# A change to a kernel

A Trainium2 kernel in raw Bass. Each change is traced through the code before it is run; then its result is given, and at the end why.

## The inputs

From the reference program:

~~~python
kernel_name = 'mk_prb_d1_jaxref_r8_ff5d57'
_drawn_inputs = setup_inputs
def setup_inputs(seed: int=0):
    np.random.seed(seed)
    _w = jnp.asarray
    def _L0_attn_setup():
        import jax, jax.numpy as jnp
        import numpy as np
        N_HEAD = 16
        N_EMBD = 128
        CHUNK = 64
        ROPE_BASE = 10000.0
        def _rope_tables(head_dim, chunk_size, dtype):
            inv_freq = 1.0 / ROPE_BASE ** (jnp.arange(0, head_dim, 2, dtype=jnp.float32) / head_dim)
            t = jnp.arange(chunk_size, dtype=jnp.float32)
            freqs = jnp.outer(t, inv_freq)
            return (jnp.cos(freqs).astype(dtype), jnp.sin(freqs).astype(dtype))
        def _apply_rope(x, cos, sin):
            d = x.shape[-1] // 2
            x1, x2 = (x[..., :d], x[..., d:])
            c = cos[None, None, :, None, :]
            s = sin[None, None, :, None, :]
            return jnp.concatenate([x1 * c + x2 * s, -x1 * s + x2 * c], axis=-1)
        key = jax.random.key(seed)
        k1, k2, k3 = jax.random.split(key, 3)
        B, T, C = (4, 512, N_EMBD)
        x = jax.random.normal(k1, (B, T, C), dtype=jnp.float32)
        w_attn = jax.random.normal(k2, (3 * C, C), dtype=jnp.float32) / np.sqrt(C)
        w_proj = jax.random.normal(k3, (C, C), dtype=jnp.float32) / np.sqrt(C)
        return {'x': x, 'w_attn': w_attn, 'w_proj': w_proj}
    _L0_attn_in = _L0_attn_setup()
    def _L0_ffn_setup():
        import jax, jax.numpy as jnp
        import numpy as np
        from jax import lax
        D = 128
        E = 8
        F = 512
        TOP_K = 2
        key = jax.random.key(seed)
        ks = jax.random.split(key, 8)
        s = 0.02
        return {'x': jax.random.normal(ks[0], (4, 256, D), dtype=jnp.float32), 'gate_w': jax.random.normal(ks[1], (D, E), dtype=jnp.float32) * s, 'gate_b': jnp.zeros((E,), dtype=jnp.float32), 'w1': jax.random.normal(ks[2], (E, D, F), dtype=jnp.float32) * s, 'b1': jnp.zeros((E, F), dtype=jnp.float32), 'w2': jax.random.normal(ks[3], (E, F, D), dtype=jnp.float32) * s, 'b2': jnp.zeros((E, D), dtype=jnp.float32)}
    _L0_ffn_in = _L0_ffn_setup()
    _d = {'L0_attn_x': _L0_attn_in['x'], 'L0_attn_w_attn': _L0_attn_in['w_attn'], 'L0_attn_w_proj': _L0_attn_in['w_proj'], 'L0_ffn_gate_w': _L0_ffn_in['gate_w'], 'L0_ffn_gate_b': _L0_ffn_in['gate_b'], 'L0_ffn_w1': _L0_ffn_in['w1'], 'L0_ffn_b1': _L0_ffn_in['b1'], 'L0_ffn_w2': _L0_ffn_in['w2'], 'L0_ffn_b2': _L0_ffn_in['b2']}
    _x0 = _d['L0_attn_x']
    _d['L0_attn_x'] = jax.random.normal(jax.random.fold_in(jax.random.key(seed), 1), (2, 2048, 128), dtype=_x0.dtype)
    del _x0
    return _d
def setup_inputs(seed=0):
    import zlib
    import numpy as np
    out = dict(_drawn_inputs(seed))
    spreads = {'L0_ffn_gate_b': (0.0, 0.1), 'L0_ffn_b1': (0.0, 0.492), 'L0_ffn_b2': (0.0, 0.1)}
    factors = {}
    for name, (base, spread) in spreads.items():
        noise = np.random.default_rng([zlib.crc32(name.encode()), seed]).standard_normal(out[name].shape)
        drawn = base * np.exp(spread * noise) if base else spread * noise
        out[name] = jnp.asarray(drawn.astype(out[name].dtype))
    for name, factor in factors.items():
        out[name] = (out[name] * factor).astype(out[name].dtype)
    return out
~~~

## The kernel

This version passes the check below. Parts that the changes do not touch are left out, as marked.

~~~python
from contextlib import ExitStack
import numpy as np
import concourse.bass as bass
from concourse import mybir
F32 = mybir.dt.float32
I32 = mybir.dt.int32
ALU = mybir.AluOpType
ACT = mybir.ActivationFunctionType
AX = mybir.AxisListType
P = 128
BATCH, SEQ, C = 2, 2048, 128
TOKENS = BATCH * SEQ
TILES = TOKENS // P
HALF = TILES // 2
HEADS, CHUNK = 16, 64
HD = C // HEADS
NJ, NG = 4, 4
GRP = NJ * HD
DIAG = 2 * GRP + HD
SWAP = [i // HD * HD + (i + HD // 2) % HD for i in range(GRP)]
SCALE = 1.0 / float(np.sqrt(HD))
ROPE_BASE = 10000.0
EPS = 1e-5
E, F, TOP_K = 8, 512, 2
FC = F // P
SLOT_TILES = TOKENS * TOP_K // P + E
SLOTS = SLOT_TILES * P
FAR = -3.0e38
K_ID, K_COS, K_SIN, K_MASK = 0, P, P + CHUNK, P + 2 * CHUNK
K_TRI = K_MASK + NJ
K_ONE = K_TRI + P
K_E8 = K_ONE + P
K_STEP = K_E8 + E
K_START = K_STEP + TILES
K_ALL = K_START + SLOT_TILES
W_B1, W_2, W_B2 = F, F + FC, F + FC + FC * C
W_ALL = W_B2 + C
# ... lines 38 to 54 left out
def build(nc, x, w_attn, w_proj, gate_w, gate_b, w1, b1, w2, b2, consts, out):
    with ExitStack() as ctx:
        def sb(name, shape, dt=F32):
            return ctx.enter_context(nc.sbuf_tensor("sb_" + name, shape, dt))
        def sem(name):
            return ctx.enter_context(nc.semaphore(name))
        xg_dram = nc.dram_tensor("slot_rows", [SLOTS, C], F32).ap()
        yg_dram = nc.dram_tensor("slot_results", [SLOTS, C], F32).ap()
        kc = sb("consts", [P, K_ALL])
        acc = sb("acc", [P, TILES, C])
# ... lines 65 to 87 left out
        both = sb("both", [P, E, TILES])
# ... lines 89 to 102 left out
        wt = sb("wt", [P, 2, TILES])
# ... lines 104 to 113 left out
        sm = sb("sm", [P, NJ * NG])
        rc = sb("rc", [P, NJ * NG])
        rexp = sb("rexp", [P, NG, NJ, HD])
        rT = sb("rT", [P, P])
        yT = sb("yT", [P, 2, P])
# ... lines 119 to 122 left out
        ys = sb("ys", [P, 4, P])
        got = [xn, sb("got", [P, TILES, C])]
        qk_ps = ctx.enter_context(nc.psum_tensor("qk_ps", [P, 4, P], F32))
        v_ps = ctx.enter_context(nc.psum_tensor("v_ps", [P, 4, P], F32))
        s_ps = ctx.enter_context(nc.psum_tensor("s_ps", [P, NJ * NG, CHUNK], F32))
        t_ps = ctx.enter_context(nc.psum_tensor("t_ps", [P, 8, P], F32))
        y_ps = ctx.enter_context(nc.psum_tensor("y_ps", [P, 4, P], F32))
        m_ps = ctx.enter_context(nc.psum_tensor("m_ps", [P, 4, P], F32))
        x_in = [sem(f"x_in{i}") for i in range(4)]
        consts_in, wraw_in, gate_in, wall_in = sem("consts_in"), sem("wraw_in"), sem("gate_in"), sem("wall_in")
        fills, wgate_ready, wT_done, wT_copied, table_ready = (
            sem("fills"), sem("wgate_ready"), sem("wT_done"), sem("wT_copied"), sem("table_ready"))
        stats_done, mv_done, power_ready, var_ready, rstd_ready, mshift_ready = (
            sem("stats_done"), sem("mv_done"), sem("power_ready"), sem("var_ready"), sem("rstd_ready"),
            sem("mshift_ready"))
        xn_ready, xnT_done, xnT_ready, lg_done, lg_ready = (
            sem("xn_ready"), sem("xnT_done"), sem("xnT_ready"), sem("lg_done"), sem("lg_ready"))
        route, counted, gap_ready, gap_exp, pos_ready, wt_ready, eid_ready = (
            sem("route"), sem("counted"), sem("gap_ready"), sem("gap_exp"), sem("pos_ready"), sem("wt_ready"),
            sem("eid_ready"))
        zeroed, scattered = sem("zeroed"), sem("scattered")
        qk_done, sines_done, prod_done, sw_done, rot_done, qm_ready, kz_ready, xv_ready = (
            sem("qk_done"), sem("sines_done"), sem("prod_done"), sem("sw_done"), sem("rot_done"), sem("qm_ready"), sem("kz_ready"), sem("xv_ready"))
        v_done, vbd_ready, s_done, max_done, sub_done, exp_done = (
            sem("v_done"), sem("vbd_ready"), sem("s_done"), sem("max_done"), sem("sub_done"), sem("exp_done"))
        sum_done, rc_done, rexp_ready, rT_done, rT_ready = (
            sem("sum_done"), sem("rc_done"), sem("rexp_ready"), sem("rT_done"), sem("rT_ready"))
        t_done, pT_ready, y_done, yT_ready, o_done, acc_done = (
            sem("t_done"), sem("pT_ready"), sem("y_done"), sem("yT_ready"), sem("o_done"), sem("acc_done"))
        xs_in = [sem(f"xs_in{b}") for b in range(2)]
        xsT_done, xsT_ready, wl_ready = sem("xsT_done"), sem("xsT_ready"), sem("wl_ready")
        h_done, hT_ready, yy_done, ys_ready = (
            sem("h_done"), sem("hT_ready"), sem("yy_done"), sem("ys_ready"))
        ys_out = [sem(f"ys_out{b}") for b in range(2)]
        gathered = [sem(f"gathered{b}") for b in range(2)]
        part_done, tile_done, out_done = sem("part_done"), sem("tile_done"), sem("out_done")
        lg_ps = y_ps[:, :, :].rearrange("p a c -> p (a c)")
        XPART = TILES // 4
        PAIR = 16 * 2 * TOP_K
        def at(n, k):
            return isinstance(n, int) and n == k
        def steady(eng, step, first, end, unroll):
            assert (end - first) % unroll == 0
            with eng.Fori(0, (end - first) // unroll, 1) as i:
                for b in range(unroll):
                    step(i * unroll + (first + b), (first + b) % RING, lambda s: True)
        def tail(step, end, first, count):
            for n in range(first, first + count):
                step(n, n % RING, lambda s, n=n: n - s < end)
        def everything(eng, attention, experts, second_attention, between):
            for k in range(HEAD):
                attention(k, k % RING, lambda s: k - s >= 0)
                between(k)
            steady(eng, attention, HEAD, HALF, 2)
            for k in range(LAG):
                tail(attention, HALF, HALF + k, 1)
                experts(k, k % RING, lambda s: k - s >= 0)
            for k in range(LAG, EXPERTS_HEAD):
                experts(k, k % RING, lambda s: True)
            steady(eng, experts, EXPERTS_HEAD, SLOT_TILES - RING, RING)
            tail(experts, SLOT_TILES, SLOT_TILES - RING, RING)
            for k in range(EXPERTS_LAG):
                tail(experts, SLOT_TILES, SLOT_TILES + k, 1)
                second_attention(HALF + k, (HALF + k) % RING, lambda s: k - s >= 0)
            for k in range(EXPERTS_LAG, HEAD):
                second_attention(HALF + k, (HALF + k) % RING, lambda s: k - s >= 0)
            steady(eng, second_attention, HALF + HEAD, TILES, 2)
            tail(second_attention, TILES, TILES, LAG)
        def wait_from(eng, semaphore, value):
            if not isinstance(value, int) or value > 0:
                eng.wait_ge(semaphore, value)
        RING = 4
        LAG, EXPERTS_LAG = 4, 2
        HEAD, EXPERTS_HEAD = 6, 8
        block = ctx.enter_context(nc.Block())
        @block.sync
        def _(sp):
            x_t = x.rearrange("b (t p) c -> p (b t) c", p=P)
            out_t = out.rearrange("b (t p) c -> p (b t) c", p=P)
            def load_x(i):
                sp.dma_start(acc[:, i * XPART:(i + 1) * XPART, :], x_t[:, i * XPART:(i + 1) * XPART, :]).then_inc(x_in[i], 16)
            load_x(0)
            sp.dma_start(kc[:, :], consts).then_inc(consts_in, 16)
            load_x(1)
            load_x(2)
            sp.wait_ge(wgate_ready, 1)
            sp.dma_start(wgate[:, 0:E], gate_w).then_inc(gate_in, 16)
            sp.dma_start(gbias[:, :], gate_b.rearrange("(a e) -> a e", a=1).partition_broadcast(P)
                         .rearrange("p a e -> p (a e)")).then_inc(gate_in, 16)
            load_x(3)
            sp.dma_start(raw[:, 0:3, :], w_attn.rearrange("(s o) c -> o s c", s=3)).then_inc(wraw_in, 16)
            sp.dma_start(raw[:, 3, :], w_proj).then_inc(wraw_in, 16)
            sp.dma_start(raw[0:E * FC, 4, :], b1.rearrange("e (f p) -> (e f) p", p=P)).then_inc(wraw_in, 16)
            sp.wait_ge(fills, 1)
            sp.dma_start(xg_dram.rearrange("(t p) c -> p t c", p=P),
                         zeros[:, :].rearrange("p (a c) -> p a c", a=1).to_broadcast([P, SLOT_TILES, C])).then_inc(zeroed, 16)
            sp.dma_start(wall[:, :, 0:F], w1.rearrange("e c f -> c e f")).then_inc(wall_in, 16)
            for e in range(E):
                sp.dma_start(wall[:, e, W_2:W_B2].rearrange("p (k d) -> p k d", k=FC),
                             w2[e].rearrange("(k p) d -> p k d", p=P)).then_inc(wall_in, 16)
            sp.dma_start(wall[:, :, W_B2:W_ALL], b2.rearrange("(a e) d -> a e d", a=1).partition_broadcast(P)
                         .rearrange("p a e d -> p (a e) d")).then_inc(wall_in, 16)
            xg_t = xg_dram.rearrange("(t p) c -> p t c", p=P)
            yg_t = yg_dram.rearrange("(t p) c -> p t c", p=P)
            def load_slots(m, b):
                sp.dma_start(xs[:, 2 * b:2 * b + 2, :], xg_t[:, bass.ds(m * 2, 2), :]).then_inc(xs_in[b], 16)
            def store_slots(m, b):
                sp.wait_ge(ys_ready, m * 2 + 2)
                sp.dma_start(yg_t[:, bass.ds(m * 2, 2), :], ys[:, 2 * b:2 * b + 2, :]).then_inc(ys_out[b], 16)
            sp.wait_ge(scattered, 16 * TOP_K * TILES)
            for m in range(2):
                load_slots(m, m)
            with sp.Fori(0, SLOT_TILES // 4 - 1, 1) as i:
                for b in range(2):
                    sp.wait_ge(xsT_done, i * 4 + (2 * b + 2))
                    load_slots(i * 2 + (b + 2), b)
                    store_slots(i * 2 + b, b)
            for m in range(SLOT_TILES // 2 - 2, SLOT_TILES // 2):
                store_slots(m, m % 2)
            with sp.Fori(0, TILES // 2, 1) as i:
                sp.wait_ge(tile_done, i * 2 + 2)
                sp.dma_start(out_t[:, bass.ds(i * 2, 2), :], acc[:, bass.ds(i * 2, 2), :]).then_inc(out_done, 16)
            sp.wait_ge(out_done, 16 * (TILES // 2))
        @block.gpsimd
        def _(pool):
            pool.memset(power[:, :], -0.5).then_inc(power_ready, 1)
            pool.wait_ge(power_ready, 1)
            for i in range(4):
                ts = slice(i * XPART, (i + 1) * XPART)
                pool.wait_ge(var_ready, i + 1)
                pool.tensor_tensor(rstd[:, ts], var[:, ts], power[:, ts], ALU.pow).then_inc(rstd_ready, 1)
                pool.wait_ge(rstd_ready, i + 1)
                pool.tensor_tensor(mshift[:, ts], nmean[:, ts], rstd[:, ts], ALU.mult).then_inc(mshift_ready, 1)
            pool.wait_ge(pos_ready, 1)
            pool.wait_ge(zeroed, 16)
            pool.wait_ge(xn_ready, TILES)
            for t in range(TILES):
                for k in range(TOP_K):
                    pool.indirect_dma_start(xg_dram, bass.IndirectOffsetOnAxis(ap=pos[:, k, t:t + 1], axis=0),
                                            xn[:, t, :], None).then_inc(scattered, 16)
            for b in range(2):
                pool.wait_ge(ys_out[b], 16 * (SLOT_TILES // 4))
            pool.wait_ge(scattered, 16 * TOP_K * TILES)
            for t in range(TILES):
                m = t // 2
                if t % 2 == 0 and m >= 2:
                    pool.wait_ge(gathered[m % 2], PAIR * (m // 2))
                for k in range(TOP_K):
                    pool.indirect_dma_start(got[k][:, t, :], None, yg_dram,
                                            bass.IndirectOffsetOnAxis(ap=pos[:, k, t:t + 1], axis=0)).then_inc(gathered[m % 2], 16)
        @block.tensor
        def _(pe):
# ... lines 275 to 292 left out
            for s in range(4):
                pe.transpose(s_ps[:, 2 * s:2 * s + 2, :], raw[:, s, :], ident)
            pe.transpose(m_ps[:, 0, 0:E * FC], raw[0:E * FC, 4, :], kc[0:E * FC, K_ID:K_ID + E * FC]).then_inc(wT_done, 1)
            def route_counts(k):
                if k == 2:
                    pe.wait_ge(route, ROUTE_BOTH)
                    pe.matmul(y_ps[:, 0:2, :], kc[:, K_TRI:K_TRI + P], both[:, :, :], start=True, stop=True)
                    pe.matmul(y_ps[:, 2:4, :], kc[:, K_ONE:K_ONE + P], both[:, :, :], start=True, stop=True).then_inc(counted, 1)
                    pe.wait_ge(route, ROUTE_READ)
            def attention(n, b, has):
                b, a = b % 2, 1 - b % 2
                if has(0):
                    wait_from(pe, prod_done, n)
                    for s in range(2):
                        mm = pe.matmul(qk_ps[:, s, :], wqk[:, s, :], xnT[:, bass.ds(n * P, P)], start=True, stop=True)
                    mm.then_inc(qk_done, 1)
                if has(1):
                    pe.wait_ge(qm_ready, n)
                    pe.wait_ge(kz_ready, n)
                    wait_from(pe, sub_done, n - 1)
                    for c in range(2):
                        cs = slice(CHUNK * c, CHUNK * (c + 1))
                        for j in range(NJ):
                            mm = pe.matmul(s_ps[cs, NG * j:NG * (j + 1), :], qm[:, a, j, cs], kz[:, a, :, cs],
                                           start=True, stop=True)
                    mm.then_inc(s_done, 1)
                if has(2):
                    pe.wait_ge(xv_ready, n - 1)
                    wait_from(pe, vbd_ready, n - 2)
                    for c in range(2):
                        mm = pe.matmul(v_ps[:, c, :], xv[:, b, c, :, :].rearrange("p r t -> p (r t)"), wv[:, :],
                                       start=True, stop=True)
                    mm.then_inc(v_done, 1)
                    pe.wait_ge(exp_done, n - 1)
                    wait_from(pe, pT_ready, n - 2)
                    for s in range(8):
                        mm = pe.transpose(t_ps[:, s, :], pr[:, b, 2 * s:2 * s + 2, :].rearrange("p h k -> p (h k)"), ident)
                    mm.then_inc(t_done, 1)
                if has(3):
                    pe.wait_ge(rexp_ready, n - 2)
                    wait_from(pe, rT_ready, n - 3)
                    wait_from(pe, acc_done, n - 4)
                    pe.transpose(m_ps[:, 0, :], rexp[:, :, :, :].rearrange("p g j d -> p (g j d)"), ident).then_inc(rT_done, 1)
                    pe.wait_ge(pT_ready, n - 2)
                    pe.wait_ge(vbd_ready, n - 2)
                    wait_from(pe, yT_ready, n - 3)
                    for g in range(2):
                        for c in range(2):
                            for j in range(NJ):
                                mm = pe.matmul(y_ps[CHUNK * g:CHUNK * (g + 1), c, :], vbd[:, a, c, g, 2 * GRP * j:2 * GRP * (j + 1)],
                                               pT[:, a, 2 * j + g, :], start=(j == 0), stop=(j == NJ - 1))
                    mm.then_inc(y_done, 1)
                if has(4):
                    pe.wait_ge(yT_ready, n - 3)
                    pe.wait_ge(rT_ready, n - 2 if has(3) else n - 3)
                    if not has(3):
                        pe.wait_ge(acc_done, n - 4)
                    pe.matmul(m_ps[:, 1, :], yT[:, b, :], wp[:, :], start=True, stop=True).then_inc(o_done, 1)
            def experts(n, b, has):
                u, b, a = b, b % 2, 1 - b % 2
                if has(0):
                    pe.wait_ge(xs_in[u // 2], (n - u) * 4 + 16)
                    wait_from(pe, xsT_ready, n)
                    pe.transpose(qk_ps[:, 0, :], xs[:, u, :], ident).then_inc(xsT_done, 1)
                if has(1):
                    pe.wait_ge(xsT_ready, n)
                    pe.wait_ge(wl_ready, n)
                    wait_from(pe, hT_ready, n - 2)
                    for f in range(FC):
                        mm = pe.matmul(s_ps[:, 8 * a + 2 * f:8 * a + 2 * f + 2, :], wl[:, (u - 1) % RING, f * P:(f + 1) * P], xsT[:, a, :],
                                       start=True, stop=True)
                    mm.then_inc(h_done, 1)
                if has(2):
                    pe.wait_ge(hT_ready, n - 1)
                    wait_from(pe, ys_ready, n - 2)
                    for f in range(FC):
                        mm = pe.matmul(v_ps[:, 0, :], hT[:, b, f, :], wl[:, (u - 2) % RING, W_2 + f * C:W_2 + (f + 1) * C],
                                       start=(f == 0), stop=(f == FC - 1))
                    mm.then_inc(yy_done, 1)
            def first_attention(n, b, has):
                if at(n, 0):
                    pe.wait_ge(wT_copied, WT_COPIES)
                attention(n, b, has)
            def experts_between(n, b, has):
                if at(n, 0):
                    pe.wait_ge(prod_done, HALF)
                if at(n, 1):
                    pe.wait_ge(sub_done, HALF)
                if at(n, 2):
                    pe.wait_ge(vbd_ready, HALF)
                experts(n, b, has)
            def second_attention(n, b, has):
                if at(n, HALF):
                    pe.wait_ge(xsT_ready, SLOT_TILES)
                if at(n, HALF + 1):
                    pe.wait_ge(hT_ready, SLOT_TILES)
                if at(n, HALF + 2):
                    pe.wait_ge(ys_ready, SLOT_TILES)
                attention(n, b, has)
            everything(pe, first_attention, experts_between, second_attention, route_counts)
        @block.scalar
        def _(act):
            for t in range(TILES):
                act.wait_ge(mshift_ready, t // XPART + 1)
                act.activation(xn[:, t, :], acc[:, t, :], ACT.Identity, bias=mshift[:, t:t + 1],
                               scale=rstd[:, t:t + 1]).then_inc(xn_ready, 1)
            act.wait_ge(wT_done, 1)
            for s, to in enumerate((wqk[:, 0, :], wqk[:, 1, :], wv[:, :], wp[:, :])):
                act.copy(to.rearrange("p (a c) -> p a c", a=2), s_ps[:, 2 * s:2 * s + 2, :]).then_inc(wT_copied, 1)
            act.copy(wall[:, :, W_B1:W_2], m_ps[:, 0, 0:E * FC].rearrange("p (e f) -> p e f", e=E)).then_inc(wT_copied, 1)
            def route_exp(k):
                if k == 3:
                    act.wait_ge(gap_ready, 1)
                    act.activation(den[:, :], gap[:, :], ACT.Exp).then_inc(gap_exp, 1)
            def attention(n, b, has):
                b, a = b % 2, 1 - b % 2
                if has(0):
                    act.wait_ge(rot_done, n + 1)
                    wait_from(act, s_done, n - 1)
                    for g in range(NG):
                        gs = slice(GRP * g, GRP * (g + 1))
                        ins = act.copy(kz[gs, b, g, :], rot[gs, 1, :])
                    ins.then_inc(kz_ready, 1)
                    for j in range(NJ):
                        ins = act.activation(qm[:, b, j, :], rot[:, 0, :], ACT.Copy, scale=kc[:, K_MASK + j:K_MASK + j + 1])
                    ins.then_inc(qm_ready, 1)
                if has(3):
                    act.wait_ge(rT_done, n - 2)
                    wait_from(act, yT_ready, n - 3)
                    act.copy(rT[:, :], m_ps[:, 0, :]).then_inc(rT_ready, 1)
                if has(1):
                    wait_from(act, v_done, n - 2)
                    act.copy(xv[:, a, :, :, :],
                             xnT[:, bass.ds((n - 1) * P, P)].rearrange("p (c r t) -> p c r t", c=2, r=1)
                             .to_broadcast([P, 2, 2, CHUNK])).then_inc(xv_ready, 1)
                if has(2):
                    act.wait_ge(v_done, n - 1)
                    wait_from(act, y_done, n - 3)
                    for c in range(2):
                        for r in range(2):
                            rs = slice(CHUNK * r, CHUNK * (r + 1))
                            src = v_ps[rs, c, :].rearrange("p (g r j d) -> p j g r d", g=2, r=2, j=NJ)[:, :, :, r, :]
                            dst = vbd[rs, b, c, :, :].rearrange("p g (j w) -> p j g w", j=NJ)[:, :, :, GRP * r:GRP * r + HD]
                            ins = act.copy(dst, src)
                    ins.then_inc(vbd_ready, 1)
                    act.wait_ge(t_done, n - 1)
                    wait_from(act, y_done, n - 3)
                    act.copy(pT[:, b, :, :], t_ps[:, :, :]).then_inc(pT_ready, 1)
                if has(1):
                    act.wait_ge(sub_done, n)
                    act.activation(pr[:, a, :, :], pr[:, a, :, :], ACT.Exp, scale=SCALE).then_inc(exp_done, 1)
            def experts(n, b, has):
                u, b, a = b, b % 2, 1 - b % 2
                if has(1):
                    act.wait_ge(h_done, n)
                    wait_from(act, yy_done, n - 2)
                    for f in range(FC):
                        ins = act.activation(hT[:, a, f, :], s_ps[:, 8 * a + 2 * f:8 * a + 2 * f + 2, :].rearrange("p a c -> p (a c)"),
                                             ACT.Gelu, bias=wl[:, (u - 1) % RING, W_B1 + f:W_B1 + f + 1])
                    ins.then_inc(hT_ready, 1)
            act.wait_ge(fills, 3)
            everything(act, attention, experts, attention, route_exp)
        @block.vector
        def _(dve):
            dve.memset(wgate[:, :], 0.0).then_inc(wgate_ready, 1)
            dve.memset(zeros[:, :], 0.0).then_inc(fills, 1)
            dve.memset(kz[:, :, :, :], 0.0).then_inc(fills, 1)
            dve.memset(vbd[:, :, :, :, :], 0.0).then_inc(fills, 1)
            def row_stats(i):
                ts = slice(i * XPART, (i + 1) * XPART)
                dve.wait_ge(x_in[i], 16)
                for t in range(i * XPART, (i + 1) * XPART):
                    dve.bn_stats(stats[:, t, :], acc[:, t, :]).then_inc(stats_done, 1)
                for t in range(i * XPART, (i + 1) * XPART):
                    dve.wait_ge(stats_done, t + 1)
                    dve.bn_aggr(mv[:, t, :], stats[:, t, :]).then_inc(mv_done, 1)
                dve.wait_ge(mv_done, (i + 1) * XPART)
                dve.tensor_scalar(nmean[:, ts], mv[:, ts, 0], -1.0, None, ALU.mult)
                dve.tensor_scalar(var[:, ts], mv[:, ts, 1], EPS, None, ALU.add).then_inc(var_ready, 1)
            def keep_transposes(g):
                dve.wait_ge(xnT_done, g + 1)
                dve.tensor_copy(xnT[:, 4 * g * P:4 * (g + 1) * P].rearrange("p (u t) -> p u t", u=4),
                                t_ps[:, 4 * (g % 2):4 * (g % 2) + 4, :]).then_inc(xnT_ready, 1)
            for i in range(6):
                if i < 4:
                    row_stats(i)
                if i == 1:
                    dve.wait_ge(consts_in, 16)
                    for f in range(2):
                        for c in range(2):
                            src = kc[:, K_COS + f * CHUNK:K_COS + (f + 1) * CHUNK].rearrange("p (a t) -> p a t", a=1)
                            dve.tensor_copy(table[:, 2 * f:2 * f + 2, c * CHUNK:(c + 1) * CHUNK],
                                            src.to_broadcast([P, 2, CHUNK])).then_inc(table_ready, 1)
                if i >= 2:
                    keep_transposes(2 * i - 4)
# ... lines 488 to 490 left out
            dve.tensor_tensor(lg[:, :, :], lg_ps[:, 0:TILES * E].rearrange("p (t e) -> p t e", e=E),
                              gbias[:, :].rearrange("p (a e) -> p a e", a=1).to_broadcast([P, TILES, E]),
                              ALU.add).then_inc(lg_ready, 1)
            dve.wait_ge(lg_ready, 1)
            steps = [0]
            def then_route(ins):
                ins.then_inc(route, 1)
                steps[0] += 1
                dve.wait_ge(route, steps[0])
            def over_e(v):
                return v.rearrange("p (t a) -> p t a", a=1).to_broadcast([P, TILES, E])
            e8 = kc[:, K_E8:K_E8 + E].rearrange("p (a e) -> p a e", a=1).to_broadcast([P, TILES, E])
            def choose(k):
# ... lines 504 to 511 left out
                else:
                    then_route(dve.tensor_tensor(both[:, :, :].rearrange("p e t -> p t e"), hot[:, 0, :, :], hot[:, 1, :, :], ALU.add))
                    assert steps[0] == ROUTE_BOTH
                    dve.tensor_tensor(gap[:, :], best[:, 1, :], best[:, 0, :], ALU.subtract).then_inc(gap_ready, 1)
            total = y_ps[:, 2:4, :].rearrange("p a c -> p (a c)")
            run_e = run[:, :].rearrange("p (e t) -> p e t", e=E)
            def count_pairs():
                dve.wait_ge(counted, 1)
                then_route(dve.tensor_copy(place[:, :, :].rearrange("p e t -> p (e t)"), total))
                then_route(dve.tensor_tensor_scan(run[:, :], kc[:, K_ONE:K_ONE + 1].to_broadcast([P, E * TILES]),
                                                  place[:, :, :].rearrange("p e t -> p (e t)"), 0.0, ALU.mult, ALU.add))
                then_route(dve.tensor_tensor(place[:, :, :], run_e, place[:, :, :], ALU.subtract))
                then_route(dve.tensor_tensor(place[:, :, :].rearrange("p e t -> p (e t)"), place[:, :, :].rearrange("p e t -> p (e t)"),
                                             y_ps[:, 0:2, :].rearrange("p a c -> p (a c)"), ALU.add))
                assert steps[0] == ROUTE_READ
# ... lines 527 to 539 left out
            def find_places():
                then_route(dve.tensor_tensor(place[:, :, :], place[:, :, :],
                                             shift[:, :].rearrange("p (e a) -> p e a", a=1).to_broadcast([P, E, TILES]), ALU.add))
                for k in range(2):
                    then_route(dve.tensor_tensor(work[:, :, :], hot[:, k, :, :], place[:, :, :].rearrange("p e t -> p t e"), ALU.mult))
                    then_route(dve.tensor_reduce(posf[:, k, :], work[:, :, :], AX.X, ALU.add))
                dve.tensor_copy(pos[:, :, :], posf[:, :, :]).then_inc(pos_ready, 1)
            def tiles_and_weights():
                then_route(dve.tensor_tensor(late[:, :, :],
                                             kc[0:1, K_START:K_START + SLOT_TILES].rearrange("p (t a) -> p t a", a=1).to_broadcast([1, SLOT_TILES, E]),
                                             ends[0:1, :].rearrange("p (a e) -> p a e", a=1).to_broadcast([1, SLOT_TILES, E]), ALU.is_ge))
                then_route(dve.tensor_reduce(eidf[:, :], late[:, :, :], AX.X, ALU.add))
                then_route(dve.tensor_scalar(eidf[:, :], eidf[:, :], float(E - 1), None, ALU.min))
                dve.tensor_copy(eid[:, :], eidf[:, :]).then_inc(eid_ready, 1)
                dve.wait_ge(gap_exp, 1)
                then_route(dve.tensor_scalar(wt[:, 1, :], den[:, :], 1.0, None, ALU.add))
                then_route(dve.reciprocal(wt[:, 0, :], wt[:, 1, :]))
                assert steps[0] == ROUTE_END - 1
                then_route(dve.tensor_tensor(wt[:, 1, :], den[:, :], wt[:, 0, :], ALU.mult))
            def route_part(k):
                if k < 2:
                    choose(k)
                if k == 2:
                    count_pairs()
                if k == 3:
                    lay_out()
                if k == 4:
                    find_places()
                if k == 5:
                    tiles_and_weights()
            def attention(n, b, has):
                b, a = b % 2, 1 - b % 2
                if has(0):
                    dve.wait_ge(qk_done, n + 1)
                    wait_from(dve, rot_done, n)
                    dve.tensor_tensor(rp[:, 2:4, :], qk_ps[:, 0:2, :], table[:, 2:4, :], ALU.mult).then_inc(sines_done, 1)
                    dve.wait_ge(sines_done, n + 1)
                    dve.tensor_tensor(rp[:, 0:2, :], qk_ps[:, 0:2, :], table[:, 0:2, :], ALU.mult).then_inc(prod_done, 1)
                    dve.stream_shuffle(sw[:, :, :], rp[:, 2:4, :], SWAP).then_inc(sw_done, 1)
                    dve.wait_ge(prod_done, n + 1)
                    dve.wait_ge(sw_done, n + 1)
                    wait_from(dve, kz_ready, n)
                    wait_from(dve, qm_ready, n)
                    dve.tensor_tensor(rot[:, :, :], rp[:, 0:2, :], sw[:, :, :], ALU.add).then_inc(rot_done, 1)
                if has(1):
                    dve.wait_ge(s_done, n)
                    wait_from(dve, sub_done, n - 1)
                    dve.tensor_reduce(mx[:, :], s_ps[:, :, :], AX.X, ALU.max).then_inc(max_done, 1)
                    dve.wait_ge(max_done, n)
                    wait_from(dve, t_done, n - 2)
                    wait_from(dve, sum_done, n - 2)
                    dve.tensor_tensor(pr[:, a, :, :], s_ps[:, :, :],
                                      mx[:, :].rearrange("p (h a) -> p h a", a=1).to_broadcast([P, NJ * NG, CHUNK]),
                                      ALU.subtract).then_inc(sub_done, 1)
                if has(2):
                    dve.wait_ge(exp_done, n - 1)
                    wait_from(dve, rc_done, n - 2)
                    dve.tensor_reduce(sm[:, :], pr[:, b, :, :], AX.X, ALU.add).then_inc(sum_done, 1)
                    dve.wait_ge(sum_done, n - 1)
                    wait_from(dve, rexp_ready, n - 2)
                    dve.reciprocal(rc[:, :], sm[:, :]).then_inc(rc_done, 1)
                    dve.wait_ge(rc_done, n - 1)
                    wait_from(dve, rT_done, n - 2)
                    dve.tensor_copy(rexp[:, :, :, :].rearrange("p g j d -> p j g d"),
                                    rc[:, :].rearrange("p (j g a) -> p j g a", j=NJ, a=1).to_broadcast([P, NJ, NG, HD])
                                    ).then_inc(rexp_ready, 1)
                if has(3):
                    dve.wait_ge(y_done, n - 2)
                    dve.wait_ge(rT_ready, n - 2)
                    wait_from(dve, o_done, n - 4)
                    for c in range(2):
                        cs = slice(CHUNK * c, CHUNK * (c + 1))
                        ins = dve.tensor_tensor(yT[:, a, cs], y_ps[:, c, cs], rT[:, cs], ALU.mult)
                    ins.then_inc(yT_ready, 1)
                if has(4):
                    dve.wait_ge(o_done, n - 3)
                    dve.tensor_tensor(acc[:, bass.ds(n - 4, 1), :], acc[:, bass.ds(n - 4, 1), :], m_ps[:, 1:2, :],
                                      ALU.add).then_inc(acc_done, 1)
            def combine(m, b, t0):
                dve.wait_ge(gathered[b], (m - b) * (PAIR // 2) + PAIR)
                for k in range(TOP_K):
                    for u in range(2):
                        here = acc[:, bass.ds(t0 + u, 1), :]
                        ins = dve.scalar_tensor_tensor(out=here, in0=got[k][:, bass.ds(t0 + u, 1), :],
                                                       scalar=wt[:, k, bass.ds(t0 + u, 1)], in1=here,
                                                       op0=ALU.mult, op1=ALU.add)
                        ins.then_inc(part_done if k == 0 else tile_done, 1)
                    if k == 0:
                        dve.wait_ge(part_done, (m + 1) * 2)
            def attention_and_combine(n, b, has):
                attention(n, b, has)
                if has(4):
                    dve.wait_ge(acc_done, n - 3)
                    combine(n - (4 + HALF), b % 2, (n - (4 + HALF)) * 2)
            def copy_weights(n, u):
                e = nc.vector.value_load(eid[0:1, bass.ds(n, 1)], min_val=0, max_val=E - 1)
                wait_from(dve, ys_ready, n - 3)
                dve.tensor_copy(wl[:, u:u + 1, :], wall[:, bass.ds(e, 1), :]).then_inc(wl_ready, 1)
            def experts(n, b, has):
                u, b = b, b % 2
                if at(n, 0):
                    copy_weights(0, 0)
                if has(0):
                    dve.wait_ge(xsT_done, n + 1)
                    wait_from(dve, h_done, n - 1)
                    dve.tensor_copy(xsT[:, b, :], qk_ps[:, 0, :]).then_inc(xsT_ready, 1)
                if has(-1):
                    copy_weights(n + 1, (u + 1) % RING)
                if has(2):
                    dve.wait_ge(yy_done, n - 1)
                    w = (u + 2) % RING
                    wait_from(dve, ys_out[w // 2], (n - (2 + w)) * 4)
                    dve.tensor_tensor(ys[:, w, :], v_ps[:, 0, :], wl[:, w, W_B2:W_B2 + C], ALU.add).then_inc(ys_ready, 1)
            def experts_between(n, b, has):
                if at(n, 0):
                    dve.wait_ge(wall_in, 16 * (E + 2))
                    dve.wait_ge(wT_copied, WT_COPIES)
                    dve.wait_ge(eid_ready, 1)
                experts(n, b, has)
            def first_attention(n, b, has):
                if at(n, 0):
                    dve.wait_ge(table_ready, 4)
                attention(n, b, has)
            everything(dve, first_attention, experts_between, attention_and_combine, route_part)
ROUTE_BOTH = 12
ROUTE_READ = ROUTE_BOTH + 4
ROUTE_END = ROUTE_READ + 10 + 4 + 3 + 3
WT_COPIES = 5
_INS = ["L0_attn_x", "L0_attn_w_attn", "L0_attn_w_proj", "L0_ffn_gate_w", "L0_ffn_gate_b",
        "L0_ffn_w1", "L0_ffn_b1", "L0_ffn_w2", "L0_ffn_b2"]
def kernel(**inputs):
    import concourse.bacc as bacc
    from concourse.bass_utils import run_bass_kernel_spmd
    nc = bacc.Bacc("TRN2", target_bir_lowering=False, num_devices=1)
    arrays = {"in_" + n: np.ascontiguousarray(inputs[n]) for n in _INS}
    arrays["in_consts"] = constants()
    aps = [nc.dram_tensor(n, a.shape, mybir.dt.from_np(a.dtype), kind="ExternalInput").ap() for n, a in arrays.items()]
    out = nc.dram_tensor("out_0", (BATCH, SEQ, C), F32, kind="ExternalOutput").ap()
    build(nc, *aps, out)
    r = run_bass_kernel_spmd(nc, [arrays], core_ids=[0])
    return r.results[0]["out_0"]
~~~

## The check

Each version is built for the chip and then run in the instruction-level simulator with its race detector on. The run must end, and the outputs must be finite and agree with the reference within bounds. A version can fail by a data race, a semaphore race, a deadlock, NaN or inf, wrong values, a read of memory that it has not written, or a refusal by the build. The simulator fills memory that was never written with NaN and refuses most reads of bytes that still belong to an earlier tile. The race detector takes semaphore waits and drains, with what follows from them, as order. Queue order serves between TensorE's matmuls and transposes, except in the row-tile case below; on another engine it does not order a compute instruction's write after an earlier compute instruction's read, whatever the distance. It also counts as data races, when nothing orders them, two engines on one PSUM bank and 32-partition quadrant, reads included; two matmuls from different row tiles of one tiling mode into one bank and quadrant; and two Pool instructions in which different Q7 cores both read or both write the same 16 partitions, the cores being counted from each operand's start partition. A wait on an engine's compute instruction covers its earlier compute instructions. Most reads of SBUF or PSUM bytes last written under another tensor's name are refused, padding included.

## Change 1, to the kernel above

~~~diff
--- before.py
+++ after.py
@@ -137,8 +137,8 @@
             sem("mshift_ready"))
         xn_ready, xnT_done, xnT_ready, lg_done, lg_ready = (
             sem("xn_ready"), sem("xnT_done"), sem("xnT_ready"), sem("lg_done"), sem("lg_ready"))
-        route, counted, gap_ready, gap_exp, pos_ready, wt_ready, eid_ready = (
-            sem("route"), sem("counted"), sem("gap_ready"), sem("gap_exp"), sem("pos_ready"), sem("wt_ready"),
+        route, counted, gap_ready, gap_exp, pos_ready, eid_ready = (
+            sem("route"), sem("counted"), sem("gap_ready"), sem("gap_exp"), sem("pos_ready"),
             sem("eid_ready"))
         zeroed, scattered = sem("zeroed"), sem("scattered")
         qk_done, sines_done, prod_done, sw_done, rot_done, qm_ready, kz_ready, xv_ready = (
@@ -155,7 +155,7 @@
             sem("h_done"), sem("hT_ready"), sem("yy_done"), sem("ys_ready"))
         ys_out = [sem(f"ys_out{b}") for b in range(2)]
         gathered = [sem(f"gathered{b}") for b in range(2)]
-        part_done, tile_done, out_done = sem("part_done"), sem("tile_done"), sem("out_done")
+        scaled, part_done, tile_done, out_done = sem("scaled"), sem("part_done"), sem("tile_done"), sem("out_done")
         lg_ps = y_ps[:, :, :].rearrange("p a c -> p (a c)")
         XPART = TILES // 4
         PAIR = 16 * 2 * TOP_K
@@ -192,7 +192,7 @@
             if not isinstance(value, int) or value > 0:
                 eng.wait_ge(semaphore, value)
         RING = 4
-        LAG, EXPERTS_LAG = 4, 2
+        LAG, EXPERTS_LAG = 5, 2
         HEAD, EXPERTS_HEAD = 6, 8
         block = ctx.enter_context(nc.Block())
         @block.sync
@@ -240,7 +240,7 @@
             for m in range(SLOT_TILES // 2 - 2, SLOT_TILES // 2):
                 store_slots(m, m % 2)
             with sp.Fori(0, TILES // 2, 1) as i:
-                sp.wait_ge(tile_done, i * 2 + 2)
+                sp.wait_ge(tile_done, i + 1)
                 sp.dma_start(out_t[:, bass.ds(i * 2, 2), :], acc[:, bass.ds(i * 2, 2), :]).then_inc(out_done, 16)
             sp.wait_ge(out_done, 16 * (TILES // 2))
         @block.gpsimd
@@ -329,10 +329,6 @@
                         mm = pe.transpose(t_ps[:, s, :], pr[:, b, 2 * s:2 * s + 2, :].rearrange("p h k -> p (h k)"), ident)
                     mm.then_inc(t_done, 1)
                 if has(3):
-                    pe.wait_ge(rexp_ready, n - 2)
-                    wait_from(pe, rT_ready, n - 3)
-                    wait_from(pe, acc_done, n - 4)
-                    pe.transpose(m_ps[:, 0, :], rexp[:, :, :, :].rearrange("p g j d -> p (g j d)"), ident).then_inc(rT_done, 1)
                     pe.wait_ge(pT_ready, n - 2)
                     pe.wait_ge(vbd_ready, n - 2)
                     wait_from(pe, yT_ready, n - 3)
@@ -344,10 +340,11 @@
                     mm.then_inc(y_done, 1)
                 if has(4):
                     pe.wait_ge(yT_ready, n - 3)
-                    pe.wait_ge(rT_ready, n - 2 if has(3) else n - 3)
-                    if not has(3):
-                        pe.wait_ge(acc_done, n - 4)
+                    wait_from(pe, acc_done, n - 4)
                     pe.matmul(m_ps[:, 1, :], yT[:, b, :], wp[:, :], start=True, stop=True).then_inc(o_done, 1)
+                if has(3):
+                    pe.wait_ge(rexp_ready, n - 2)
+                    pe.transpose(m_ps[:, 0, :], rexp[:, :, :, :].rearrange("p g j d -> p (g j d)"), ident).then_inc(rT_done, 1)
             def experts(n, b, has):
                 u, b, a = b, b % 2, 1 - b % 2
                 if has(0):
@@ -406,6 +403,10 @@
                     act.activation(den[:, :], gap[:, :], ACT.Exp).then_inc(gap_exp, 1)
             def attention(n, b, has):
                 b, a = b % 2, 1 - b % 2
+                if has(4):
+                    act.wait_ge(rT_done, n - 3)
+                    wait_from(act, yT_ready, n - 4)
+                    act.copy(rT[:, :], m_ps[:, 0, :]).then_inc(rT_ready, 1)
                 if has(0):
                     act.wait_ge(rot_done, n + 1)
                     wait_from(act, s_done, n - 1)
@@ -416,10 +417,6 @@
                     for j in range(NJ):
                         ins = act.activation(qm[:, b, j, :], rot[:, 0, :], ACT.Copy, scale=kc[:, K_MASK + j:K_MASK + j + 1])
                     ins.then_inc(qm_ready, 1)
-                if has(3):
-                    act.wait_ge(rT_done, n - 2)
-                    wait_from(act, yT_ready, n - 3)
-                    act.copy(rT[:, :], m_ps[:, 0, :]).then_inc(rT_ready, 1)
                 if has(1):
                     wait_from(act, v_done, n - 2)
                     act.copy(xv[:, a, :, :, :],
@@ -450,8 +447,20 @@
                         ins = act.activation(hT[:, a, f, :], s_ps[:, 8 * a + 2 * f:8 * a + 2 * f + 2, :].rearrange("p a c -> p (a c)"),
                                              ACT.Gelu, bias=wl[:, (u - 1) % RING, W_B1 + f:W_B1 + f + 1])
                     ins.then_inc(hT_ready, 1)
+            def attention_and_scale(n, b, has):
+                attention(n, b, has)
+                if has(4):
+                    m = n - (4 + HALF)
+                    if at(n, HALF + 4):
+                        act.wait_ge(route, ROUTE_END)
+                    act.wait_ge(gathered[b % 2], (m - b % 2) * (PAIR // 2) + PAIR)
+                    for k in range(TOP_K):
+                        for u in range(2):
+                            rows = got[k][:, bass.ds(m * 2 + u, 1), :]
+                            ins = act.activation(rows, rows, ACT.Copy, scale=wt[:, k, bass.ds(m * 2 + u, 1)])
+                    ins.then_inc(scaled, 1)
             act.wait_ge(fills, 3)
-            everything(act, attention, experts, attention, route_exp)
+            everything(act, attention, experts, attention_and_scale, route_exp)
         @block.vector
         def _(dve):
             dve.memset(wgate[:, :], 0.0).then_inc(wgate_ready, 1)
@@ -567,7 +576,7 @@
                     find_places()
                 if k == 5:
                     tiles_and_weights()
-            def attention(n, b, has):
+            def attention(n, b, has, meanwhile=None):
                 b, a = b % 2, 1 - b % 2
                 if has(0):
                     dve.wait_ge(qk_done, n + 1)
@@ -576,61 +585,66 @@
                     dve.wait_ge(sines_done, n + 1)
                     dve.tensor_tensor(rp[:, 0:2, :], qk_ps[:, 0:2, :], table[:, 0:2, :], ALU.mult).then_inc(prod_done, 1)
                     dve.stream_shuffle(sw[:, :, :], rp[:, 2:4, :], SWAP).then_inc(sw_done, 1)
+                if has(5):
+                    dve.wait_ge(o_done, n - 4)
+                    if has(4):
+                        dve.wait_ge(rT_done, n - 3)
+                    dve.tensor_tensor(acc[:, bass.ds(n - 5, 1), :], acc[:, bass.ds(n - 5, 1), :], m_ps[:, 1:2, :],
+                                      ALU.add).then_inc(acc_done, 1)
+                if has(0):
                     dve.wait_ge(prod_done, n + 1)
                     dve.wait_ge(sw_done, n + 1)
                     wait_from(dve, kz_ready, n)
                     wait_from(dve, qm_ready, n)
                     dve.tensor_tensor(rot[:, :, :], rp[:, 0:2, :], sw[:, :, :], ALU.add).then_inc(rot_done, 1)
+                if has(4):
+                    dve.wait_ge(y_done, n - 3)
+                    dve.wait_ge(rT_ready, n - 3)
+                    wait_from(dve, o_done, n - 5)
+                    for c in range(2):
+                        cs = slice(CHUNK * c, CHUNK * (c + 1))
+                        ins = dve.tensor_tensor(yT[:, b, cs], y_ps[:, c, cs], rT[:, cs], ALU.mult)
+                    ins.then_inc(yT_ready, 1)
+                if meanwhile is not None and has(5):
+                    meanwhile(0)
                 if has(1):
                     dve.wait_ge(s_done, n)
                     wait_from(dve, sub_done, n - 1)
                     dve.tensor_reduce(mx[:, :], s_ps[:, :, :], AX.X, ALU.max).then_inc(max_done, 1)
+                if has(3):
+                    dve.wait_ge(sum_done, n - 2)
+                    wait_from(dve, rexp_ready, n - 3)
+                    dve.reciprocal(rc[:, :], sm[:, :]).then_inc(rc_done, 1)
+                if has(1):
                     dve.wait_ge(max_done, n)
                     wait_from(dve, t_done, n - 2)
                     wait_from(dve, sum_done, n - 2)
                     dve.tensor_tensor(pr[:, a, :, :], s_ps[:, :, :],
                                       mx[:, :].rearrange("p (h a) -> p h a", a=1).to_broadcast([P, NJ * NG, CHUNK]),
                                       ALU.subtract).then_inc(sub_done, 1)
+                if has(3):
+                    dve.wait_ge(rc_done, n - 2)
+                    wait_from(dve, rT_done, n - 3)
+                    dve.tensor_copy(rexp[:, :, :, :].rearrange("p g j d -> p j g d"),
+                                    rc[:, :].rearrange("p (j g a) -> p j g a", j=NJ, a=1).to_broadcast([P, NJ, NG, HD])
+                                    ).then_inc(rexp_ready, 1)
+                if meanwhile is not None and has(5):
+                    meanwhile(1)
                 if has(2):
                     dve.wait_ge(exp_done, n - 1)
                     wait_from(dve, rc_done, n - 2)
                     dve.tensor_reduce(sm[:, :], pr[:, b, :, :], AX.X, ALU.add).then_inc(sum_done, 1)
-                    dve.wait_ge(sum_done, n - 1)
-                    wait_from(dve, rexp_ready, n - 2)
-                    dve.reciprocal(rc[:, :], sm[:, :]).then_inc(rc_done, 1)
-                    dve.wait_ge(rc_done, n - 1)
-                    wait_from(dve, rT_done, n - 2)
-                    dve.tensor_copy(rexp[:, :, :, :].rearrange("p g j d -> p j g d"),
-                                    rc[:, :].rearrange("p (j g a) -> p j g a", j=NJ, a=1).to_broadcast([P, NJ, NG, HD])
-                                    ).then_inc(rexp_ready, 1)
-                if has(3):
-                    dve.wait_ge(y_done, n - 2)
-                    dve.wait_ge(rT_ready, n - 2)
-                    wait_from(dve, o_done, n - 4)
-                    for c in range(2):
-                        cs = slice(CHUNK * c, CHUNK * (c + 1))
-                        ins = dve.tensor_tensor(yT[:, a, cs], y_ps[:, c, cs], rT[:, cs], ALU.mult)
-                    ins.then_inc(yT_ready, 1)
-                if has(4):
-                    dve.wait_ge(o_done, n - 3)
-                    dve.tensor_tensor(acc[:, bass.ds(n - 4, 1), :], acc[:, bass.ds(n - 4, 1), :], m_ps[:, 1:2, :],
-                                      ALU.add).then_inc(acc_done, 1)
-            def combine(m, b, t0):
-                dve.wait_ge(gathered[b], (m - b) * (PAIR // 2) + PAIR)
-                for k in range(TOP_K):
-                    for u in range(2):
-                        here = acc[:, bass.ds(t0 + u, 1), :]
-                        ins = dve.scalar_tensor_tensor(out=here, in0=got[k][:, bass.ds(t0 + u, 1), :],
-                                                       scalar=wt[:, k, bass.ds(t0 + u, 1)], in1=here,
-                                                       op0=ALU.mult, op1=ALU.add)
-                        ins.then_inc(part_done if k == 0 else tile_done, 1)
+            def attention_and_combine(n, b, has):
+                m = n - (5 + HALF)
+                def combine(k):
+                    pair = acc[:, bass.ds(m * 2, 2), :]
+                    dve.wait_ge(scaled, m + 1)
                     if k == 0:
-                        dve.wait_ge(part_done, (m + 1) * 2)
-            def attention_and_combine(n, b, has):
-                attention(n, b, has)
-                if has(4):
-                    dve.wait_ge(acc_done, n - 3)
-                    combine(n - (4 + HALF), b % 2, (n - (4 + HALF)) * 2)
+                        dve.wait_ge(acc_done, n - 4)
+                    else:
+                        dve.wait_ge(part_done, m + 1)
+                    dve.tensor_tensor(pair, pair, got[k][:, bass.ds(m * 2, 2), :], ALU.add).then_inc(tile_done if k else part_done, 1)
+                attention(n, b, has, combine)
             def copy_weights(n, u):
                 e = nc.vector.value_load(eid[0:1, bass.ds(n, 1)], min_val=0, max_val=E - 1)
                 wait_from(dve, ys_ready, n - 3)
~~~

### Trace

1. The diff, hunk by hunk.
- Hunk 1 drops the semaphore `wt_ready`, which no printed line uses.
- Hunk 2 adds the semaphore `scaled`.
- Hunk 3 sets `LAG` from 4 to 5; it touches `everything` on PE, ACT and DVE.
- Hunk 4 makes the output store wait `tile_done >= i + 1`.
- Hunk 5 removes from the head of PE `has(3)` the transpose of `rexp` into `m_ps[:, 0, :]`, with the waits on `rexp_ready`, `rT_ready` and `acc_done`.
- Hunk 6 makes PE `has(4)` wait `yT_ready >= n - 3` and `acc_done >= n - 4`, drops the `rT_ready` wait, and puts the transpose after the projection matmul, behind `rexp_ready >= n - 2`.
- Hunks 7 and 8 move the ACT copy `m_ps[:, 0, :]` to `rT` from `has(3)` to `has(4)` at the top of the step.
- Hunk 9 adds `attention_and_scale`: ACT scales `got[k]` in place by `wt` and raises `scaled`.
- Hunk 10 adds the argument `meanwhile`.
- Hunk 11 moves the DVE stages: `acc` add to `has(5)`, `yT` to `has(4)` with slot `b`, `rc` and `rexp` to `has(3)`, `sm` last; `combine` becomes two adds over a pair of tiles.

2. Counts. Each semaphore rises once per tile, so a stage `has(s)` at step n handles tile n - s and leaves its count at n - s + 1. PE step n leaves `y_done` and `rT_done` at n - 2 and `o_done` at n - 3. ACT step n leaves `rT_ready` at n - 3. DVE step n leaves `acc_done` at n - 4, `yT_ready` at n - 3, `rc_done` and `rexp_ready` at n - 2, `sum_done` at n - 1. PE `has(4)` at step n needs `yT_ready >= n - 3` and `acc_done >= n - 4`, both from DVE step n.

3. Is there a cycle in the first steps? PE step 3 runs `has(3)`: `yT_ready >= 0` is skipped, and the transpose waits `rexp_ready >= 1` from DVE step 3, which needs `sum_done >= 1` (DVE step 2) and `s_done >= 3` (PE step 3, earlier). So `rT_done` reaches 1. ACT step 4 copies `rT` after `rT_done >= 1`. DVE step 4 writes `yT` of tile 0 after `y_done >= 1` and `rT_ready >= 1`. PE step 4 waits `yT_ready >= 1` before its y matmuls, which DVE gives after `rot`, needing only `qk_done >= 5` and `kz_ready >= 4`. DVE step 5 adds into `acc` after `o_done >= 1` and `rT_done >= 2`, both from PE step 4. Every wait points back or to an earlier place of the same step; a middle step such as 10 has the same shape.

4. The bank of `m_ps`. `m_ps` is [128, 4, 128] fp32, 2048 bytes per partition: one bank, all four quadrants. The Trainium skill, "PSUM — Partial Sum Buffer", states that any two engines on one bank and quadrant collide, ScalarE read against VectorE read included, at disjoint columns too. Four accesses use it: PE matmul into slot 1 and PE transpose into slot 0 at step n, ACT read of slot 0 and DVE read of slot 1 at step n + 1.

5. PE writes against the readers. At PE step n the matmul waits `acc_done >= n - 4`, which covers the DVE read of step n. It waits `yT_ready >= n - 3`, whose writer waited `rT_ready >= n - 3`, so the ACT read of step n is covered as well, and the removed `rT_ready` waits are replaced. Both readers of step n + 1 wait `rT_done >= n - 2`, raised by the transpose that follows the matmul on the PE queue. The writes are ordered on both sides.

6. ACT read against DVE read. In the passing code they were chained: DVE waited `o_done`, whose matmul waited `rT_ready`, and the next transpose waited `acc_done`. Is the chain kept? Take n = 5, the first step with `has(5)`.
- ACT: `act.wait_ge(rT_done, n - 3)` is 2, `wait_from(act, yT_ready, n - 4)` is 1, then `act.copy(rT[:, :], m_ps[:, 0, :])` for tile 1.
- DVE: `dve.wait_ge(o_done, n - 4)` is 1, `dve.wait_ge(rT_done, n - 3)` is 2, then the add reads `m_ps[:, 1:2, :]` for tile 0.

Does ACT follow DVE? `yT_ready = 1` comes from DVE step 4, before this add. The last waits of ACT step 4 are `t_done >= 3` and `sub_done >= 4`, from step 4 too. `rT_done = 2` comes from PE step 4, which waited `rexp_ready >= 2`, DVE step 4. Nothing reaches DVE step 5's add.

Does DVE follow ACT? Before the add, DVE step 5 waits `qk_done >= 6`, `rot_done >= 5`, `sines_done >= 6`. PE step 5 `has(0)` waits only `prod_done >= 5`. The waits on `kz_ready` and `qm_ready` come after the add, and their value 5 belongs to ACT step 4. The wait `rT_ready >= 2` stands in `has(4)`, after the add. Both reads are released by the same increment of `rT_done` and have no order between them: two engines on one bank and quadrant. The same holds at step 10 (`rT_done >= 7`) and up to step 19.

7. The moved SBUF stages. `yT[:, b]` at step n holds tile n - 4 and PE reads `yT[:, b, :]` at step n: parity agrees. Its overwrite waits `o_done >= n - 5`, the read of step n - 2. `rT` is rewritten after `yT_ready >= n - 4`. `sm` is rewritten after `rc_done >= n - 2`, this step's reciprocal; `rc` after `rexp_ready >= n - 3`; `rexp` after `rT_done >= n - 3`. `pr[:, a]` keeps `sum_done >= n - 2`. These close.

8. `LAG = 5`. The tail covers steps 16 to 20, so `has(5)` reaches tile 15 at step 20, where `has(4)` is false and PE writes nothing more to `m_ps`. `HEAD = 6` still passes the first `has(5)` step, and `EXPERTS_HEAD = 8` exceeds 5. In the second half, step 21 is the first `has(5)`, m = 0; step 36 gives m = 15.

9. Scale and combine. ACT at n = 20 has m = 0, `b % 2 = 0`, and waits `gathered[0] >= 64` with `PAIR = 64`; m = 15 waits `gathered[1] >= 14 * 32 + 64 = 512`, eight pairs. `wt` is read after `route >= ROUTE_END`, the last `then_route`. `got[0]` is `xn`, whose gather follows `scattered`. An in-place `Copy` with a pointer scale has the form of the `qm` activation. DVE waits `scaled >= m + 1`, `acc_done >= n - 4` (32 at m = 15, covering tiles 30 and 31) and `part_done >= m + 1`. `tile_done` rises once per pair to 16, matching `i + 1`.

10. Lines in `choose`, `constants` and `lay_out` are partly left out; nothing above rests on them.

11. Weighing. No deadlock, wrong index or unwritten read was found. The one fault is in step 6: the ACT copy from `m_ps[:, 0, :]` and the DVE add from `m_ps[:, 1:2, :]` share a bank without order on every schedule, first at attention step 5. The forecast is a data race reported as a PSUM bank conflict.

Verdict before the run: it fails with a data race (chance of passing: 4 in 100).

### Result

The version failed with a data race.

~~~text
PsumBankConflict: PSUM bank conflict (core 0): DVE READ(m_ps) and the earlier Activation READ(m_ps) both use PSUM bank 7, partitions 0-31, and nothing orders them: the earlier instruction is Activation instruction #103 and engine DVE is only synchronized with Activation instructions through #87.
Prior Instruction I-2027 : ACT TensorCopy wait:S[yT_ready]>=1 out=[dt.float32@sb_rT_set:[[128, 128], [1, 128]]] in=[dt.float32@m_ps_set:[[512, 128], [1, 128]]]  update:S[rT_ready]++1
Current Instruction I-2971 : DVE TensorTensor wait:S[rT_done]>=2 out=[dt.float32@sb_acc_set:[[4096, 128], [1, 128]]] in=[dt.float32@sb_acc_set:[[4096, 128], [1, 128]], dt.float32@m_ps_set+128:[[512, 128], [1, 128]]] op=AluOpType.add  update:S[acc_done]++1
~~~

## Trying a fix

Step 6 found it: Activation I-2027 and DVE I-2971 are the reads of bank 7 at n = 5, with `yT_ready` >= 1 and `rT_done` >= 2. DVE must follow ACT's copy, so the add has to wait for `rT_ready`, which already implies `rT_done`.

~~~diff
--- before.py
+++ after.py
@@ -589,5 +589,5 @@
                     dve.wait_ge(o_done, n - 4)
                     if has(4):
-                        dve.wait_ge(rT_done, n - 3)
+                        dve.wait_ge(rT_ready, n - 3)
                     dve.tensor_tensor(acc[:, bass.ds(n - 5, 1), :], acc[:, bass.ds(n - 5, 1), :], m_ps[:, 1:2, :],
                                       ALU.add).then_inc(acc_done, 1)
~~~

ACT's copy in step n now precedes DVE's add, and the next copy follows a transpose behind that add's `acc_done`. The copy needs only PE and DVE step n - 1, so no cycle arises. At step 20, without `has(4)`, DVE step 19 has already waited `rT_ready` >= 16. No count or space changes. The remaining risk is a second fault that this early stop hid, in the scaling or combining of the second half. Chance of passing: 90 in 100.

The patched version passed the check.

The pass confirms that the added order closes the conflict and that no second fault showed; the patched version was not run on a chip. This is a cure. The overlap of ACT's copy with DVE's add that it takes away is the fault itself; the moved stages stay where the change put them. "DVE must follow" is too strong: either order would do. "The copy needs only PE and DVE step n - 1" omits ACT's own queue, which in the second half includes the wait on `gathered`; no cycle follows.

## Why change 1 failed

The rule comes from the Trainium skill, "PSUM — Partial Sum Buffer": two engines on one bank and quadrant collide, two readers included, even at disjoint columns. Before the change the projection matmul waited for ACT's copy and the next transpose for DVE's add, so the reads alternated; the change issues the matmul and the transpose together, and one increment of `rT_done` releases both reads. By that page a chip could be harmed too: overlapping reads raise `PSUM_COLLISION` and mostly return wrong data (not run).

The trace in hindsight. Step 6 decided it.

Step 8 must be read narrowly in "PE writes nothing more to `m_ps`" at step 20: the second attention later transposes into `m_ps[:, 0, :]` from n = 19, that is `HALF + 3`, on; the words hold for the tail step alone. The range in step 6, "up to step 19", covers the first half; the pair recurs at steps 21 to 35. The patched version's pass bears out, in the simulator, that steps 3, 7 and 9 hid no second fault.

Five details are inexact, without effect on the verdict. Step 2 says that each semaphore rises once per tile, which holds for the attention's stages; `scaled`, `part_done` and `tile_done` rise once per pair. Step 3 says that `rot` needs only `qk_done >= 5` and `kz_ready >= 4`, but it also waits `qm_ready >= 4`, from the same ACT step. Step 4 counts four accesses to `m_ps`, which holds for the attention alone: the setup's transpose of `raw[0:E * FC, 4, :]` and ACT's copy into `wall` use the bank too, and PE waits `wT_copied` before the attention. Step 9 likens the in-place `Copy` to the `qm` activation, which takes a pointer scale but is not in place, since it reads `rot`. Step 10 calls `constants` and `lay_out` partly left out, but no line of either body is printed, and declarations such as that of `pr` are left out too.

To carry over. When pipeline stages are moved between steps, list every engine that touches each PSUM bank and 32-partition quadrant and check each pair of accesses from different engines for an order, reader against reader included. Two readers on different engines released by the same producer increment are not ordered by it; a wait by one, directly or through another engine, on the other's semaphore orders them.
